# A change to a kernel

A Trainium2 kernel in Tile for eight cores. Each change is traced through the code before it is run; then its result is given, and at the end why.

## The inputs

From the reference program:

~~~python
kernel_name = 'mk_flamingo_gated_d1_seqx_r4_2bcc33'
~~~

The reference program's inputs, by name, type and shape, before any split over the cores:

~~~text
x: bfloat16 [8, 256, 512]
ctx_2048: bfloat16 [8, 256, 512]
mask_Bx1x2048_fk1: bfloat16 [8, 1, 512]
g_xattn: bfloat16 [1]
g_ffn: bfloat16 [1]
L0_xattn_Wq: bfloat16 [256, 256]
L0_xattn_bq: bfloat16 [256]
L0_xattn_Wk: bfloat16 [256, 256]
L0_xattn_bk: bfloat16 [256]
L0_xattn_Wv: bfloat16 [256, 256]
L0_xattn_bv: bfloat16 [256]
L0_ffn_Wr: bfloat16 [32, 512]
L0_ffn_U: bfloat16 [32, 512, 16]
L0_ffn_V: bfloat16 [32, 16, 512]
L0_ffn_attr: bfloat16 [32, 32]
L0_ffn_Wa: bfloat16 [1, 32]
~~~

## The kernel

This version passes the check below.

~~~python
from concourse import bass, mybir
from concourse.libnrt import PhysicalAddress
from concourse.masks import make_identity
from concourse.replica_groups import get_dma_mask_from_physical
import concourse.tile as tile
F32 = mybir.dt.float32
BF16 = mybir.dt.bfloat16
ALU = mybir.AluOpType
ACTF = mybir.ActivationFunctionType
ET = mybir.EngineType
AX = mybir.AxisListType
R8 = ("core_a", "core_b", "hbm")
T = 512
EPS = 1e-5
LIM_K, LIM_Q = 450.0, 200.0
def input_shard_spec():
    return {
        "x": (R8, None, None),
        "ctx_2048": (R8, None, None),
        "mask_Bx1x2048_fk1": (R8, None, None),
    }
def logical_to_phys(logical, node):
    for k in range(128):
        pa = PhysicalAddress.from_phys(k, node_id=node)
        if pa.to_logical() == logical:
            return pa
    raise AssertionError(logical)
def kernel(tc: tile.TileContext, ins: dict, outs: list) -> None:
    nc = tc.nc
    x_d, c_d, m_d = ins["x"], ins["ctx_2048"], ins["mask_Bx1x2048_fk1"]
    out = outs[0]
    V, G, S, P = nc.vector, nc.gpsimd, nc.scalar, nc.tensor
    FG = [(0, 128), (128, 64), (192, 64)]
    with (
        tc.sbuf_pool(name="const", bufs=1) as cp,
        tc.sbuf_pool(name="work", bufs=2) as wp,
        tc.sbuf_pool(name="epool", bufs=12) as ep,
        tc.psum_pool(name="ps_s", bufs=3) as ps_s,
        tc.psum_pool(name="ps_acc", bufs=1) as ps_acc,
        tc.psum_pool(name="ps_w", bufs=1) as ps_w,
    ):
        x_sb = cp.tile([128, 2, T], BF16, name="x_sb")
        ctx_sb = cp.tile([128, 2, T], BF16, name="ctx_sb")
        w_sb = cp.tile([128, 3, 2, 256], BF16, name="w_sb")
        nc.sync.dma_start(out=x_sb[:, 0], in_=x_d[0, 0:128, :])
        S.dma_start(out=x_sb[:, 1], in_=x_d[0, 128:256, :])
        nc.sync.dma_start(out=w_sb[:, 0], in_=ins["L0_xattn_Wk"].rearrange("(a p) c -> p a c", p=128))
        S.dma_start(out=w_sb[:, 1], in_=ins["L0_xattn_Wq"].rearrange("(a p) c -> p a c", p=128))
        nc.sync.dma_start(out=ctx_sb[:], in_=c_d[0].rearrange("(a p) t -> p a t", p=128))
        nc.sync.dma_start(out=w_sb[:, 2], in_=ins["L0_xattn_Wv"].rearrange("(a p) c -> p a c", p=128))
        ident = cp.tile([128, 128], BF16, name="ident")
        ones = cp.tile([128, 128], BF16, name="ones")
        bpad = cp.tile([1, 2, 16, 32], BF16, name="bpad")
        wT = cp.tile([128, 2, 2, 16, 32], BF16, name="wT")
        V.memset(ones[:], 1.0)
        G.affine_select(ident[:], ones[:], [[-1, 128]], ALU.is_equal, 0.0, base=0, channel_multiplier=1)
        V.memset(bpad[:], 0.0)
        V.memset(bpad[:, 0, :, 16:17], 1.0)
        V.memset(bpad[:, 1, :, 17:18], 999424.0)
        V.memset(wT[:], 0.0)
        eps_t = cp.tile([128, 1], F32, name="eps_t")
        V.memset(eps_t[:], EPS)
        ones_t = cp.tile([128, 128], BF16, name="ones_t")
        V.memset(ones_t[:], 1.0 / T)
        bones = cp.tile([128, 4], BF16, name="bones")
        lim = cp.tile([128, 2], F32, name="lim")
        V.memset(lim[:, 0:1], LIM_K)
        V.memset(lim[:, 1:2], LIM_Q)
        mhalf = cp.tile([128, 1], F32, name="mhalf")
        V.memset(mhalf[:], -0.5)
        mone = cp.tile([128, 4], F32, name="mone")
        G.memset(mone[:], -1.0)
        bvb = cp.tile([128, 256], BF16, name="bvb")
        msk = cp.tile([128, 4], BF16, name="msk")
        gg = cp.tile([128, 2], BF16, name="gg")
        for bi, nm in enumerate(("L0_xattn_bk", "L0_xattn_bq")):
            S.dma_start(out=bpad[:, bi, :, 0:16], in_=ins[nm].rearrange("(o h d) -> o h d", o=1, d=16))
        G.dma_start(out=msk[:], in_=m_d[0, 0].rearrange("(p c) -> p c", c=4))
        G.dma_start(out=bvb[:], in_=ins["L0_xattn_bv"].rearrange("(o c) -> o c", o=1).broadcast_to([128, 256]))
        G.dma_start(out=gg[:, 0:1], in_=ins["g_xattn"].rearrange("(o c) -> o c", o=1).broadcast_to([128, 1]))
        G.dma_start(out=gg[:, 1:2], in_=ins["g_ffn"].rearrange("(o c) -> o c", o=1).broadcast_to([128, 1]))
        S.preload_act_table_set("natural_log_exp_and_others")
        wr_sb = cp.tile([32, T], BF16, name="wr_sb")
        nc.sync.dma_start(out=wr_sb[:], in_=ins["L0_ffn_Wr"][:, :])
        attr_sb = cp.tile([32, 32], BF16, name="attr_sb")
        nc.sync.dma_start(out=attr_sb[:], in_=ins["L0_ffn_attr"][:, :])
        wa_sb = cp.tile([32, 1], BF16, name="wa_sb")
        nc.sync.dma_start(out=wa_sb[:], in_=ins["L0_ffn_Wa"].rearrange("o a -> a o"))
        u_sb = cp.tile([128, 32, 64], BF16, name="u_sb")
        v_sb = cp.tile([128, 4, T], BF16, name="v_sb")
        st = cp.tile([128, 2, V.BN_STATS_DIM], F32, name="st")
        mv = cp.tile([128, 2, 2], F32, name="mv")
        rstd = cp.tile([128, 2], F32, name="rstd")
        wvT = cp.tile([128, 2, 256], BF16, name="wvT")
        bias = cp.tile([128, 8], F32, name="bias")
        kT = cp.tile([128, 4, T], BF16, name="kT")
        qT = cp.tile([128, 4, T], BF16, name="qT")
        vaug = cp.tile([128, 4, 16, 17], BF16, name="vaug")
        def w_half(wi, o, pool, tag, act=False):
            pt = pool.tile([128, 2, 128], BF16, name="pt", tag=tag)
            for a in range(2):
                P.transpose(pt[:, a], w_sb[:, wi, o, a * 128 : (a + 1) * 128], ident[:])
            dst = wT[:, wi, :, 8 * o : 8 * o + 8, 0:16]
            src = pt[:].rearrange("p a (h d) -> p a h d", d=16)
            if wi == 0:
                V.tensor_copy(dst, src)
                return
            for a in range(2):
                if act:
                    S.activation(dst[:, a], src[:, a], ACTF.Copy, scale=rstd[:, a : a + 1])
                else:
                    V.tensor_scalar(dst[:, a], src[:, a], rstd[:, a : a + 1], None, ALU.mult)
        def project(i, which, pool, tag, act=False):
            src = ctx_sb if which == 0 else xc
            dst = kT if which == 0 else qT
            pp = pool.tile([128, T], F32, name="pp", tag=tag)
            for a in range(2):
                P.matmul(
                    pp[:],
                    wT[:, which, a].rearrange("p h d -> p (h d)")[:, i * 128 : (i + 1) * 128],
                    src[:, a],
                    start=a == 0,
                    stop=a == 1,
                )
            kq[i, which] = pp
            if act is not None:
                evac_kq(i, which, act)
        kq = {}
        sqk = {}
        okc, okn = {}, {}
        accs = {}
        def square(i, which, eng):
            t = cp.tile([128, T], BF16, name=f"sqk{which}{i}")
            src = (kT if which == 0 else qT)[:, i]
            eng.tensor_tensor(t[:], src, src, ALU.mult)
            sqk[i, which] = t
        def check_norms(i0):
            ch = accs[i0 // 2][:, 272:336].rearrange("p (w i c j) -> p w i c j", w=2, i=2, c=4)
            for w in range(2):
                for i in range(2):
                    for c in range(4):
                        P.matmul(
                            ch[:, w, i, c],
                            sqk[i0 + i, w][:, c * 128 : (c + 1) * 128],
                            bones[:],
                            start=False,
                            stop=True,
                            skip_group_check=True,
                        )
            mx = cp.tile([128, 2], F32, name=f"mx{i0}")
            V.tensor_reduce(mx[:], ch.rearrange("p w i c j -> p w (i c j)"), AX.X, ALU.max)
            okc[i0] = cp.tile([128, 2], BF16, name=f"okc{i0}")
            V.tensor_tensor(okc[i0][:], mx[:], lim[:], ALU.is_le)
        def count_ok(i0):
            cn = accs[i0 // 2][0:1, 336:337]
            for w in range(2):
                P.matmul(
                    cn, okc[i0][:, w : w + 1], ones[:, 0:1], start=False, stop=w == 1, skip_group_check=True
                )
            okn[i0] = cp.tile([1, 1], mybir.dt.int32, name=f"okn{i0}")
            V.tensor_copy(okn[i0][:], cn)
        def evac_kq(i, which, act):
            pp = kq.pop((i, which))
            dst = kT if which == 0 else qT
            o = dst[:, i].rearrange("k (c p) -> k c p", c=4)
            r = pp[:].rearrange("k (p c) -> k c p", c=4)
            b = bias[:, 4 * which + i : 4 * which + i + 1]
            if act == "split":
                S.activation(o[:, 0:2], r[:, 0:2], ACTF.Identity, bias=b)
                V.tensor_scalar(o[:, 2:4], r[:, 2:4], b, None, ALU.add)
            elif act:
                S.activation(o, r, ACTF.Identity, bias=b)
            else:
                V.tensor_scalar(o, r, b, None, ALU.add)
        def v_weights(pool, tag):
            pt = pool.tile([128, 2, 256], BF16, name="ptv", tag=tag)
            for a in range(2):
                for o in range(2):
                    P.transpose(pt[:, a, o * 128 : (o + 1) * 128], w_sb[:, 2, o, a * 128 : (a + 1) * 128], ident[:])
            V.tensor_copy(wvT[:], pt[:])
        bvm = cp.tile([128, 4, 256], BF16, name="bvm")
        def project_v():
            pp = ps_s.tile([128, 4, 256], F32, name="ppv", tag="sp")
            for c in range(4):
                for a in range(2):
                    P.matmul(
                        pp[:, c],
                        ctx_sb[:, a].rearrange("k (p c) -> k c p", c=4)[:, c],
                        wvT[:, a],
                        start=a == 0,
                        stop=a == 1,
                    )
            return pp
        def evac_v(pp):
            for c in range(4):
                V.scalar_tensor_tensor(
                    vaug[:, c, :, 0:16],
                    pp[:, c].rearrange("p (h d) -> p h d", d=16),
                    msk[:, c : c + 1],
                    bvm[:, c].rearrange("p (h d) -> p h d", d=16),
                    ALU.mult,
                    ALU.add,
                )
        tg = cp.tile([128, 2], F32, name="tg")
        itmg = cp.tile([128, 4], F32, name="itmg")
        tmz = cp.tile([128, 4], F32, name="tmz")
        def gates():
            S.activation(tg[:], gg[:], ACTF.Exp, scale=2.0)
            G.tensor_scalar(tg[:], tg[:], 1.0, None, ALU.add)
            G.tensor_tensor(tg[:], tg[:], mone[:, 0:2], ALU.pow)
            G.tensor_scalar(tg[:], tg[:], -2.0, 1.0, ALU.mult, ALU.add)
            G.tensor_scalar(itmg[:], msk[:], tg[:, 0:1], None, ALU.mult)
            G.tensor_scalar(tmz[:], itmg[:], 0.0, 1e-30, ALU.is_equal, ALU.mult)
            G.tensor_tensor(itmg[:], itmg[:], tmz[:], ALU.add)
            G.tensor_tensor(itmg[:], itmg[:], mone[:], ALU.pow)
        xc = cp.tile([128, 2, T], BF16, name="xc")
        xcT = cp.tile([128, 4, 256], BF16, name="xcT")
        wrr = cp.tile([128, 4, 32], BF16, name="wrr")
        wrT = cp.tile([128, 4, 34], BF16, name="wrT")
        G.memset(wrT[:, :, 32], 1.0 / T)
        G.memset(wrT[:, :, 33], -1.0 / T)
        aw = cp.tile([128, 32], F32, name="aw")
        def prep_x():
            pt = ps_w.tile([128, 2, 4, 128], BF16, name="ptx", tag="w")
            for a in range(2):
                for c in range(4):
                    P.transpose(pt[:, a, c], xc[:, a].rearrange("k (p c) -> k c p", c=4)[:, c], ident[:])
            for a in range(2):
                V.tensor_copy(xcT[:, :, a * 128 : (a + 1) * 128], pt[:, a])
        def prep_router():
            pt = accs[0][:, 340:500].rearrange("p (c s) -> p c s", c=5)
            for c in range(4):
                P.matmul(
                    pt[:, c],
                    wr_sb[:].rearrange("k (p c) -> k c p", c=4)[:, c],
                    ident[0:32, 0:32],
                    start=False,
                    stop=True,
                    skip_group_check=True,
                )
            P.matmul(pt[0:32, 4], attr_sb[:], ident[0:32, 0:32], start=False, stop=True, skip_group_check=True)
            V.tensor_copy(wrr[:], pt[:, 0:4])
            atT = cp.tile([32, 32], BF16, name="atT")
            V.tensor_copy(atT[:], pt[0:32, 4])
            war = cp.tile([32, 128], BF16, name="war")
            V.tensor_copy(war[:], wa_sb[:].broadcast_to([32, 128]))
            router_in.extend([war, atT])
        router_in = []
        def prep_attr():
            war, atT = router_in
            pz = accs[1][:, 340:404].rearrange("p (w s) -> p w s", w=2)
            P.matmul(pz[:, 0], war[:], atT[:], start=False, stop=True, skip_group_check=True)
            for c in range(4):
                P.matmul(pz[:, 1], ones_t[:], wrr[:, c], start=False, stop=c == 3, skip_group_check=True)
            awl = cp.tile([128, 32], F32, name="awl")
            V.tensor_copy(awl[:], pz[:, 0])
            V.tensor_tensor(
                wrT[:, :, 0:32], wrr[:], pz[:, 1].unsqueeze(1).broadcast_to([128, 4, 32]), ALU.subtract
            )
            S.activation(aw[:], awl[:], ACTF.Exp, scale=-1.0)
        def router_gate():
            V.tensor_scalar(aw[:], aw[:], 1.0, None, ALU.add)
            V.reciprocal(aw[:], aw[:])
        uc = cp.tile([128, 4, T], BF16, name="uc")
        um = cp.tile([128, T], BF16, name="um")
        def u_view(c):
            return u_sb[:, :, c * 16 : (c + 1) * 16].rearrange("p s r -> p r s")
        um_ps = []
        def prep_um(half):
            if half == 0:
                um_ps.append(ps_w.tile([128, T], F32, name="pm", tag="w"))
            pm = um_ps[0]
            for c in (2 * half, 2 * half + 1):
                P.matmul(pm[:].rearrange("p (r s) -> p r s", r=16), ones_t[:], u_view(c), start=c == 0, stop=c == 3)
            if half == 1:
                V.tensor_copy(um[:], pm[:])
        def prep_u(c):
            G.tensor_tensor(
                uc[:, c].rearrange("p (r s) -> p r s", r=16),
                u_view(c),
                um[:].rearrange("p (r s) -> p r s", r=16),
                ALU.subtract,
            )
        at_t = [cp.tile([128, 4, n], BF16, name=f"at{g}") for g, (lo, n) in enumerate(FG)]
        x2_t = [cp.tile([128, 4, n], BF16, name=f"x2_{g}") for g, (lo, n) in enumerate(FG)]
        sq_t = [cp.tile([128, 4, n], BF16, name=f"sq{g}") for g, (lo, n) in enumerate(FG)]
        GRP = [(0, 0), (0, 64), (1, 0), (2, 0)]
        lands = [cp.tile([128, 8, T * n // 128], BF16, name=f"land{g}") for g, (lo, n) in enumerate(FG)]
        with tc.collective(
            replica_groups=[list(range(8))], shared_outs=[l[:] for l in lands], sems=3
        ) as cc:
            es = {}
            tail = {}
            def burst(n, hold=False, pre=0, pairs=(0, 1)):
                i, c = divmod(n, 4)
                held = None
                for pair in pairs:
                    sp = ps_s.tile([128, 2, T], F32, name="sp", tag="sp")
                    if pair == pairs[0]:
                        for _ in range(pre):
                            P.matmul(sp[:, 0], ident[:], x_sb[:, 0], start=True, stop=True)
                    for jj in range(2):
                        j = pair * 2 + jj
                        P.matmul(
                            sp[:, jj],
                            kT[32 * j : 32 * j + 32, i, c * 128 : (c + 1) * 128],
                            qT[32 * j : 32 * j + 32, i, :],
                            start=True,
                            stop=True,
                        )
                    e = ep.tile([128, 2, T], BF16, name="e")
                    es[n, pair] = e
                    def act(e=e, sp=sp):
                        S.activation(e[:], sp[:], ACTF.Exp, scale=0.25)
                    if hold and pair == 1:
                        held = act
                    else:
                        act()
                return held
            def pv(n, pair, e=None, acc=None):
                i, c = divmod(n, 4)
                first = c == 0 and pair == 0
                if acc is None:
                    if first:
                        accs[i] = ps_acc.tile([128, T], F32, name="acc", tag="acc")
                    acc = accs[i]
                    e = es.pop((n, pair))
                av = acc[:, 0:272].rearrange("p (c h e) -> p c h e", c=4, h=4)
                for jj in range(2):
                    j = pair * 2 + jj
                    for tcn in range(4):
                        P.matmul(
                            av[:, tcn, j],
                            e[:, jj, tcn * 128 : (tcn + 1) * 128],
                            vaug[:, c, 4 * i + j],
                            start=first and jj == 0 and tcn == 0,
                            stop=pair == 1 and c == 3 and jj == 1 and tcn == 3,
                            skip_group_check=True,
                        )
            def normalise(i, last):
                g, off = GRP[i]
                av = accs[i][:, 0:272].rearrange("p (c h e) -> p c h e", c=4, h=4)
                at = at_t[g][:, :, off : off + 64]
                r = wp.tile([128, 4, 4], F32, name="r")
                V.scalar_tensor_tensor(
                    r[:], av[:, :, :, 16], 1e-36, itmg[:].unsqueeze(2).broadcast_to([128, 4, 4]), ALU.max, ALU.mult
                )
                V.reciprocal(r[:], r[:])
                V.tensor_tensor(
                    at.rearrange("p c (h d) -> p c h d", d=16),
                    av[:, :, :, 0:16],
                    r[:].unsqueeze(3).broadcast_to([128, 4, 4, 16]),
                    ALU.mult,
                )
                if i >= 2:
                    add_x(i)
            def add_x(i):
                g, off = GRP[i]
                at, x2, sq = (t[:, :, off : off + 64] for t in (at_t[g], x2_t[g], sq_t[g]))
                E = V if i >= 1 else G
                E.tensor_tensor(x2, at, xcT[:, :, 64 * i : 64 * i + 64], ALU.add)
                E = G if i == 0 else V
                E.tensor_tensor(sq, x2, x2, ALU.mult)
            def exact_max(i0, acc, cur):
                mrow = cp.tile([1, 2, T], BF16, name=f"mrow{i0}")
                for i in range(2):
                    nc.sync.dma_start(
                        out=mrow[:, i].rearrange("o (c p) -> o c p", c=4),
                        in_=m_d[0].rearrange("o (p c) -> o c p", c=4),
                    )
                V.tensor_scalar(mrow[:], mrow[:], 1.0, None, ALU.subtract)
                for j in range(4):
                    nc.sync.dma_start(out=kT[32 * j + 17 : 32 * j + 18, i0 : i0 + 2], in_=mrow[:])
                nm = cp.tile([128, 4, 8], BF16, name=f"nm{i0}")
                mxr = cp.tile([128, 1], F32, name=f"mxr{i0}")
                for h in range(8):
                    i, j = i0 + h // 4, h % 4
                    for c in range(4):
                        sp = ps_w.tile([128, T], F32, name="spm", tag="w")
                        P.matmul(
                            sp[:],
                            qT[32 * j : 32 * j + 32, i, c * 128 : (c + 1) * 128],
                            kT[32 * j : 32 * j + 32, i, :],
                            start=True,
                            stop=True,
                        )
                        V.tensor_reduce(mxr[:], sp[:], AX.X, ALU.max)
                        V.tensor_scalar(nm[:, c, h : h + 1], mxr[:], -1.0, None, ALU.mult)
                nt = ps_w.tile([8, 4, 128], BF16, name="nt", tag="w")
                for c in range(4):
                    P.transpose(nt[:, c], nm[:, c], ident[:])
                nms = cp.tile([8, T], BF16, name=f"nms{i0}")
                V.tensor_copy(nms[:], nt[:].rearrange("h c p -> h (c p)"))
                for h in range(8):
                    i, j = i0 + h // 4, h % 4
                    nc.sync.dma_start(out=qT[32 * j + 16 : 32 * j + 17, i], in_=nms[h : h + 1, :])
                for n in range(4 * i0, max(es)[0] + 1):
                    i, c = divmod(n, 4)
                    for pair in range(2):
                        pending = (n, pair) in es
                        if n > cur and not pending:
                            continue
                        e = es[n, pair] if pending else wp.tile([128, 2, T], BF16, name="er")
                        for jj in range(2):
                            j = pair * 2 + jj
                            sp = ps_w.tile([128, T], F32, name="spr", tag="w")
                            P.matmul(
                                sp[:],
                                kT[32 * j : 32 * j + 32, i, c * 128 : (c + 1) * 128],
                                qT[32 * j : 32 * j + 32, i, :],
                                start=True,
                                stop=True,
                            )
                            sps = wp.tile([128, T], F32, name="sps")
                            V.tensor_copy(sps[:], sp[:])
                            S.activation(e[:, jj], sps[:], ACTF.Exp, scale=0.25)
                        if not pending:
                            pv(n, pair, e=e, acc=acc)
            def guard(i0, cur):
                engines = [ET.PE, ET.DVE, ET.Activation, ET.SP]
                ok = nc.values_load(okn[i0][:], engines=engines, min_val=0, max_val=256)
                with tc.If(ok < 256, preferred_fallthrough_block=False):
                    exact_max(i0, accs.get(i0), cur)
            def ffn(g):
                lo, n = FG[g]
                last = g == 2
                hv = 128 // n
                w = T // hv
                at, x2, sq = at_t[g], x2_t[g], sq_t[g]
                def bank(shape, nm):
                    if last:
                        return ps_s.tile(shape, F32, name=nm, tag="sp")
                    return ps_w.tile(shape, F32, name=nm, tag="w")
                def score(dst, t, rhs, fresh):
                    for c in range(4):
                        for a in range(hv):
                            P.matmul(
                                dst[a * n : a * n + n], t[:, c], rhs(c), start=c == 0 and not fresh, stop=c == 3,
                                skip_group_check=True,
                            )
                def attn_back(dst, start):
                    pw = 128 // hv
                    for a in range(hv):
                        for c in range(4):
                            P.matmul(
                                dst[a * n : a * n + n].rearrange("k (p c) -> k c p", c=4)[:, c],
                                at[:, c],
                                ident[:, a * pw : a * pw + pw],
                                start=start and c == 0,
                                stop=not start and c == 3,
                                skip_group_check=True,
                            )
                def x_back(dst):
                    for a in range(hv):
                        P.matmul(
                            dst[a * n : a * n + n],
                            ident[:, lo % 128 : lo % 128 + n],
                            x_sb[:, lo // 128, a * w : a * w + w],
                            start=True,
                            stop=False,
                            skip_group_check=True,
                        )
                if last:
                    st2 = tail["st2"]
                    stt, sst = st2[:, 0], st2[:, 1]
                    hub = bank([128, T], "hub")[:]
                else:
                    stt = sst = accs[1 + g][:, 408:443]
                sc, ss = stt[:, 0:34], sst[:, 34:35]
                if last:
                    hu = hub[:, 192:448].rearrange("k (m t) -> k m t", m=4)
                score(sc, x2, lambda c: wrT[:, c], not last)
                score(ss, sq, lambda c: ones_t[:, 0:1], not last)
                if not last:
                    scs = wp.tile([128, 35], F32, name=f"scs{g}")
                    V.tensor_copy(scs[:], stt[:, 0:35])
                    sc, ss = scs[:, 0:34], scs[:, 34:35]
                def hidden(hu, ms=range(4)):
                    for m in ms:
                        for c in range(4):
                            P.matmul(
                                hu[:, m],
                                uc[:, c, m * 128 : (m + 1) * 128],
                                x2[:, c],
                                start=c == 0,
                                stop=c == 3,
                            )
                if last:
                    hidden(hu)
                rs = wp.tile([128, 1], F32, name=f"rs{g}")
                vb = wp.tile([128, 1], F32, name=f"vb{g}")
                m8 = wp.tile([128, 8], F32, name=f"m8{g}")
                if last:
                    mm = wp.tile([128, 2], F32, name=f"mm{g}")
                    V.tensor_copy(mm[:], sc[:, 32:34])
                    V.max(m8[:], sc[:, 0:32])
                    V.tensor_scalar(vb[:], mm[:, 0:1], mm[:, 1:2], EPS, ALU.mult, ALU.add)
                    S.activation(rs[:], ss, ACTF.Ln, bias=vb[:])
                    S.activation(rs[:], rs[:], ACTF.Exp, scale=-0.5)
                else:
                    V.tensor_scalar(vb[:], sc[:, 32:33], sc[:, 33:34], EPS, ALU.mult, ALU.add)
                    V.max(m8[:], sc[:, 0:32])
                    V.tensor_tensor(vb[:], vb[:], ss, ALU.add)
                    G.tensor_tensor(rs[:], vb[:], mhalf[:], ALU.pow)
                sc = sc[:, 0:32]
                d = wp.tile([128, 32], F32, name=f"d{g}")
                V.tensor_scalar(d[:], sc, m8[:, 0:1], None, ALU.subtract)
                if not last:
                    yield
                p = wp.tile([128, 32], F32, name=f"p{g}")
                z = wp.tile([128, 1], F32, name=f"z{g}")
                S.activation(p[:], d[:], ACTF.Exp, scale=rs[:], accum_out=z[:])
                yield
                hus = wp.tile([128, 4, n], BF16, name=f"hus{g}")
                if not last:
                    hu = bank([128, 4, n], "hu")[:]
                    hidden(hu)
                if last:
                    V.tensor_copy(hus[:], hu)
                    gx = hub[:, 448 : 448 + n]
                    xa = ps_acc.tile([128, w], F32, name="xa", tag="acc")[:]
                    x_back(xa)
                    attn_back(xa, False)
                    xs = wp.tile([128, w], F32, name=f"xs{g}")
                    S.copy(xs[:], xa)
                mp = wp.tile([128, 4, 32], BF16, name=f"mp{g}")
                s2 = wp.tile([128, 1], F32, name=f"s2{g}")
                ga = wp.tile([128, 1], F32, name=f"ga{g}")
                junk = wp.tile([128, 32], F32, name=f"junk{g}")
                hg = wp.tile([128, 4, n], BF16, name=f"hg{g}")
                V.scalar_tensor_tensor(
                    mp[:],
                    sc.unsqueeze(1).broadcast_to([128, 4, 32]),
                    m8[:, 1:2],
                    p[:].unsqueeze(1).broadcast_to([128, 4, 32]),
                    ALU.is_ge,
                    ALU.mult,
                    accum_out=s2[:],
                )
                def expand(src):
                    P.matmul(
                        gx,
                        src[0:n].rearrange("k q s -> k (q s)"),
                        ident[0:n, 0:n],
                        start=True,
                        stop=True,
                        skip_group_check=True,
                    )
                    V.tensor_tensor(hg[:], gx.unsqueeze(1).broadcast_to([128, 4, n]), hus[:], ALU.mult)
                if last:
                    expand(mp)
                V.scalar_tensor_tensor(junk[:], mp[:, 0], 4.0, aw[:], ALU.mult, ALU.mult, accum_out=ga[:])
                rr = wp.tile([128, 1], F32, name=f"rr{g}")
                co = wp.tile([128, 1], F32, name=f"co{g}")
                rt = wp.tile([128, 1], F32, name=f"rt{g}")
                V.scalar_tensor_tensor(rr[:], z[:], 4e-8, s2[:], ALU.mult, ALU.add)
                V.reciprocal(rr[:], rr[:])
                V.scalar_tensor_tensor(rt[:], rs[:], tg[:, 1:2], rr[:], ALU.mult, ALU.mult)
                V.scalar_tensor_tensor(co[:], ga[:], 0.8, rr[:], ALU.mult, ALU.mult)
                V.scalar_tensor_tensor(co[:], co[:], 3.6, rt[:], ALU.add, ALU.mult)
                if not last:
                    mpc = wp.tile([128, 4, 32], BF16, name=f"mpc{g}")
                    V.tensor_scalar(mpc[:], mp[:], co[:], None, ALU.mult)
                    V.tensor_copy(hus[:], hu)
                    yield
                    gx = bank([128, n], "gx")[:] if g == 0 else tail["st2"][:, 1, 64:128]
                    expand(mpc)
                    yield
                y = bank([128, w], "y")[:]
                yo = wp.tile([128, w], BF16, name=f"yo{g}")
                if not last:
                    x_back(y)
                    attn_back(y, False)
                    yield
                for m in range(4):
                    for a in range(hv):
                        P.matmul(
                            y[a * n : a * n + n],
                            hg[:, m],
                            v_sb[:, m, a * w : a * w + w],
                            start=last and m == 0,
                            stop=m == 3,
                            skip_group_check=True,
                        )
                if last:
                    V.scalar_tensor_tensor(yo[:], y, co[:], xs[:], ALU.mult, ALU.add)
                else:
                    S.copy(yo[:], y)
                send(g, yo)
            def send(g, yo):
                lo, n = FG[g]
                hv = 128 // n
                sem = cc.sems[g]
                for arm in tc.SwitchCoreId([ET.Pool, ET.SP], n=128):
                    base = arm.logical - arm.logical % 8
                    rank = arm.logical % 8
                    pas = [logical_to_phys(base + r, arm.node_id_4) for r in range(8)]
                    masks = [get_dma_mask_from_physical(pa.phys, pas[0].phys) for pa in pas]
                    if rank:
                        cc.remote_dma(
                            lands[g][:, rank],
                            yo[:],
                            remote_sem=sem,
                            pid=pas[0].pnc,
                            routing_id=pas[0].rid,
                            dma_engine_mask=masks[rank],
                        )
                    else:
                        if g == 0:
                            cc.wait_entry_barrier(synchronizes=[l[:] for l in lands])
                        store(g, out[0:1, lo : lo + n, :], yo[:].unsqueeze(1))
                        cc.wait_inc(sem, sum(bin(m).count("1") for m in masks[1:]), acquire=[lands[g][:]])
                        store(g, out[1:8, lo : lo + n, :], lands[g][:, 1:8])
            def store(g, dst, src):
                n = FG[g][1]
                if n == 128:
                    nc.sync.dma_start(out=dst.rearrange("b t h -> t b h"), in_=src)
                    return
                for a in range(2):
                    nc.sync.dma_start(
                        out=dst[:, :, a * 256 : a * 256 + 256].rearrange("b t h -> t b h"),
                        in_=src[a * n : a * n + n],
                    )
            with tc.manual_schedule(engines={ET.PE, ET.DVE, ET.Activation, ET.Pool}):
                warm = ps_w.tile([128, T], F32, name="warm", tag="w")
                def warm_up(k):
                    for _ in range(k):
                        P.matmul(warm[:, 0:128], ones[:], ones[:], start=True, stop=True)
                warm_up(26)
                G.memset(u_sb[:, 0, 0:1], 0.0)
                nc.sync.dma_start(out=u_sb[:], in_=ins["L0_ffn_U"].rearrange("s (p c) r -> p s (c r)", c=4))
                for qq in range(4):
                    nc.sync.dma_start(
                        out=v_sb[32 * qq : 32 * qq + 32],
                        in_=ins["L0_ffn_V"].rearrange("s (m q) h -> q s m h", q=4)[qq],
                    )
                V.bn_stats(st[:, 0], x_sb[:, 0])
                V.bn_stats(st[:, 1], x_sb[:, 1])
                for a in range(2):
                    V.bn_aggr(mv[:, a], st[:, a : a + 1])
                S.activation(rstd[:], mv[:, :, 1], ACTF.Ln, bias=eps_t[:])
                S.activation(rstd[:], rstd[:], ACTF.Exp, scale=-0.5)
                w_half(0, 0, ps_s, "sp")
                for a in range(2):
                    V.tensor_scalar(xc[:, a], x_sb[:, a], mv[:, a, 0:1], None, ALU.subtract)
                w_half(1, 0, ps_s, "sp", act=True)
                warm_up(9)
                project(0, 0, ps_s, "sp", act=None)
                bps = ps_acc.tile([128, 8], F32, name="bps", tag="acc")
                for w in range(2):
                    for n in range(4):
                        P.matmul(
                            bps[:, 4 * w + n : 4 * w + n + 1],
                            bpad[:, w].rearrange("o h d -> o (h d)")[:, n * 128 : (n + 1) * 128],
                            ones[0:1, 0:1],
                            start=True,
                            stop=True,
                        )
                    if w == 0:
                        V.tensor_copy(bias[:, 0:4], bps[:, 0:4])
                        evac_kq(0, 0, False)
                        project(0, 1, ps_s, "sp", act=None)
                    else:
                        S.copy(bias[:, 4:8], bps[:, 4:8])
                        evac_kq(0, 1, True)
                gates()
                v_weights(ps_w, "w")
                for c in range(4):
                    G.tensor_copy(vaug[:, c, :, 16], msk[:, c : c + 1].broadcast_to([128, 16]))
                    V.tensor_scalar(bvm[:, c], bvb[:], msk[:, c : c + 1], None, ALU.mult)
                G.affine_select(bones[:], ones[:, 0:4], [[-32, 4]], ALU.is_ge, 0.0, base=0, channel_multiplier=1)
                G.affine_select(bones[:], bones[:], [[32, 4]], ALU.is_ge, 0.0, base=15, channel_multiplier=-1)
                burst(0)
                ppv = project_v()
                w_half(0, 1, ps_w, "w")
                w_half(1, 1, ps_acc, "acc")
                evac_v(ppv)
                def dummy(k):
                    wd = ps_w.tile([128, T], F32, name="wd", tag="w")
                    for _ in range(k):
                        P.matmul(wd[:], ident[:], x_sb[:, 0], start=True, stop=True)
                gens = {}
                def step(g):
                    def run():
                        if g not in gens:
                            gens[g] = ffn(g)
                        next(gens[g], None)
                    return run
                def proj(i, w):
                    return lambda: project(i, w, ps_w, "w")
                def u(c):
                    return lambda: prep_u(c)
                def sqr(i, w, eng):
                    return lambda: square(i, w, eng)
                def warm_acc(k):
                    def run():
                        for _ in range(k):
                            P.matmul(
                                accs[max(accs)][:, 408:512], ident[:], x_sb[:, 0, 0:104], start=False, stop=True,
                                skip_group_check=True,
                            )
                    return run
                def um_half(h):
                    return lambda: prep_um(h)
                def norm(i):
                    return lambda: normalise(i, i == 3)
                def ax(i):
                    return lambda: add_x(i)
                def count(i0):
                    return lambda: count_ok(i0)
                def fall(i0, cur):
                    return lambda: guard(i0, cur)
                def norms(i0):
                    return lambda: check_norms(i0)
                def b(n, *pairs):
                    return lambda: burst(n, pairs=pairs or (0, 1))
                def av(n, *pairs):
                    def run():
                        for pair in pairs or (0, 1):
                            pv(n, pair)
                    return run
                def held(n):
                    return lambda: tail.update(held=burst(n, hold=True))
                def release():
                    tail.pop("held")()
                def st2():
                    tail["st2"] = ps_s.tile([128, 2, T], F32, name="stt", tag="sp")
                program = [
                    [b(1), proj(1, 0), sqr(0, 0, G), sqr(0, 1, G), sqr(1, 0, G)],
                    [b(2), proj(1, 1), sqr(1, 1, V), av(0)],
                    [b(3), proj(2, 0), sqr(2, 0, G), av(1), prep_router],
                    [b(4), proj(2, 1), sqr(2, 1, G), av(2), norms(0)],
                    [b(5), count(0), proj(3, 0), sqr(3, 0, G), av(3)],
                    [b(6), fall(0, 3), norm(0), proj(3, 1), sqr(3, 1, V), b(7), av(4), prep_attr, um_half(0)],
                    [b(8), av(5), norms(2), um_half(1), u(0), u(1), router_gate],
                    [b(9), count(2), av(6), av(7), norm(1), prep_x, ax(0), ax(1), u(2), u(3)],
                    [fall(2, 7), b(10), step(0), step(0)],
                    [b(11), av(8), av(9)],
                    [b(12), step(0), av(10)],
                    [b(13), av(11), norm(2), step(0)],
                    [b(14), step(1), step(0)],
                    [b(15), step(0), av(12), step(1), av(13), av(14), step(1), av(15), norm(3)],
                    [st2, step(1), step(1), step(2), step(1), step(2)],
                ]
                for slot in program:
                    for f in slot:
                        f()
~~~

## The check

Each version is built for the chip and then run in the instruction-level simulator with its race detector on. The run must end, and the outputs must be finite and agree with the reference within bounds. A version can fail by a data race, a semaphore race, a deadlock, NaN or inf, wrong values, a read of memory that it has not written, or a refusal by the build. The simulator fills memory that was never written with NaN and refuses most reads of bytes that still belong to an earlier tile. Tile gives a tile its slot at its first write; tiles of one tag take their slots in the order in which the code first writes them, while other ready work may be reordered; a deadlock over slots is found when the kernel is built.

## Change 1, to the kernel above

~~~diff
--- before.py
+++ after.py
@@ -34,7 +34,7 @@
     with (
         tc.sbuf_pool(name="const", bufs=1) as cp,
         tc.sbuf_pool(name="work", bufs=2) as wp,
-        tc.sbuf_pool(name="epool", bufs=12) as ep,
+        tc.sbuf_pool(name="epool", bufs=16) as ep,
         tc.psum_pool(name="ps_s", bufs=3) as ps_s,
         tc.psum_pool(name="ps_acc", bufs=1) as ps_acc,
         tc.psum_pool(name="ps_w", bufs=1) as ps_w,
@@ -129,13 +129,25 @@
         sqk = {}
         okc, okn = {}, {}
         accs = {}
+        unopened = set()
+        def acc_of(i):
+            if i not in accs:
+                accs[i] = ps_acc.tile([128, T], F32, name="acc", tag="acc")
+                unopened.add(i)
+            return accs[i]
+        def opens(i):
+            if i in unopened:
+                unopened.remove(i)
+                return True
+            return False
         def square(i, which, eng):
             t = cp.tile([128, T], BF16, name=f"sqk{which}{i}")
             src = (kT if which == 0 else qT)[:, i]
             eng.tensor_tensor(t[:], src, src, ALU.mult)
             sqk[i, which] = t
         def check_norms(i0):
-            ch = accs[i0 // 2][:, 272:336].rearrange("p (w i c j) -> p w i c j", w=2, i=2, c=4)
+            k = i0 // 2
+            ch = acc_of(k)[:, 272:336].rearrange("p (w i c j) -> p w i c j", w=2, i=2, c=4)
             for w in range(2):
                 for i in range(2):
                     for c in range(4):
@@ -143,7 +155,7 @@
                             ch[:, w, i, c],
                             sqk[i0 + i, w][:, c * 128 : (c + 1) * 128],
                             bones[:],
-                            start=False,
+                            start=opens(k),
                             stop=True,
                             skip_group_check=True,
                         )
@@ -228,13 +240,13 @@
             for a in range(2):
                 V.tensor_copy(xcT[:, :, a * 128 : (a + 1) * 128], pt[:, a])
         def prep_router():
-            pt = accs[0][:, 340:500].rearrange("p (c s) -> p c s", c=5)
+            pt = acc_of(0)[:, 340:500].rearrange("p (c s) -> p c s", c=5)
             for c in range(4):
                 P.matmul(
                     pt[:, c],
                     wr_sb[:].rearrange("k (p c) -> k c p", c=4)[:, c],
                     ident[0:32, 0:32],
-                    start=False,
+                    start=opens(0),
                     stop=True,
                     skip_group_check=True,
                 )
@@ -317,15 +329,10 @@
                     else:
                         act()
                 return held
-            def pv(n, pair, e=None, acc=None):
+            def pv(n, pair):
                 i, c = divmod(n, 4)
-                first = c == 0 and pair == 0
-                if acc is None:
-                    if first:
-                        accs[i] = ps_acc.tile([128, T], F32, name="acc", tag="acc")
-                    acc = accs[i]
-                    e = es.pop((n, pair))
-                av = acc[:, 0:272].rearrange("p (c h e) -> p c h e", c=4, h=4)
+                e = es.pop((n, pair))
+                av = acc_of(i)[:, 0:272].rearrange("p (c h e) -> p c h e", c=4, h=4)
                 for jj in range(2):
                     j = pair * 2 + jj
                     for tcn in range(4):
@@ -333,7 +340,7 @@
                             av[:, tcn, j],
                             e[:, jj, tcn * 128 : (tcn + 1) * 128],
                             vaug[:, c, 4 * i + j],
-                            start=first and jj == 0 and tcn == 0,
+                            start=opens(i),
                             stop=pair == 1 and c == 3 and jj == 1 and tcn == 3,
                             skip_group_check=True,
                         )
@@ -361,7 +368,7 @@
                 E.tensor_tensor(x2, at, xcT[:, :, 64 * i : 64 * i + 64], ALU.add)
                 E = G if i == 0 else V
                 E.tensor_tensor(sq, x2, x2, ALU.mult)
-            def exact_max(i0, acc, cur):
+            def exact_max(i0):
                 mrow = cp.tile([1, 2, T], BF16, name=f"mrow{i0}")
                 for i in range(2):
                     nc.sync.dma_start(
@@ -397,10 +404,9 @@
                 for n in range(4 * i0, max(es)[0] + 1):
                     i, c = divmod(n, 4)
                     for pair in range(2):
-                        pending = (n, pair) in es
-                        if n > cur and not pending:
+                        if (n, pair) not in es:
                             continue
-                        e = es[n, pair] if pending else wp.tile([128, 2, T], BF16, name="er")
+                        e = es[n, pair]
                         for jj in range(2):
                             j = pair * 2 + jj
                             sp = ps_w.tile([128, T], F32, name="spr", tag="w")
@@ -414,13 +420,12 @@
                             sps = wp.tile([128, T], F32, name="sps")
                             V.tensor_copy(sps[:], sp[:])
                             S.activation(e[:, jj], sps[:], ACTF.Exp, scale=0.25)
-                        if not pending:
-                            pv(n, pair, e=e, acc=acc)
-            def guard(i0, cur):
+            def guard(i0):
+                assert all((n, pair) in es for n in range(4 * i0, max(es)[0]) for pair in range(2))
                 engines = [ET.PE, ET.DVE, ET.Activation, ET.SP]
                 ok = nc.values_load(okn[i0][:], engines=engines, min_val=0, max_val=256)
                 with tc.If(ok < 256, preferred_fallthrough_block=False):
-                    exact_max(i0, accs.get(i0), cur)
+                    exact_max(i0)
             def ffn(g):
                 lo, n = FG[g]
                 last = g == 2
@@ -708,8 +713,8 @@
                     return lambda: add_x(i)
                 def count(i0):
                     return lambda: count_ok(i0)
-                def fall(i0, cur):
-                    return lambda: guard(i0, cur)
+                def fall(i0):
+                    return lambda: guard(i0)
                 def norms(i0):
                     return lambda: check_norms(i0)
                 def b(n, *pairs):
@@ -727,16 +732,17 @@
                     tail["st2"] = ps_s.tile([128, 2, T], F32, name="stt", tag="sp")
                 program = [
                     [b(1), proj(1, 0), sqr(0, 0, G), sqr(0, 1, G), sqr(1, 0, G)],
-                    [b(2), proj(1, 1), sqr(1, 1, V), av(0)],
-                    [b(3), proj(2, 0), sqr(2, 0, G), av(1), prep_router],
-                    [b(4), proj(2, 1), sqr(2, 1, G), av(2), norms(0)],
-                    [b(5), count(0), proj(3, 0), sqr(3, 0, G), av(3)],
-                    [b(6), fall(0, 3), norm(0), proj(3, 1), sqr(3, 1, V), b(7), av(4), prep_attr, um_half(0)],
-                    [b(8), av(5), norms(2), um_half(1), u(0), u(1), router_gate],
-                    [b(9), count(2), av(6), av(7), norm(1), prep_x, ax(0), ax(1), u(2), u(3)],
-                    [fall(2, 7), b(10), step(0), step(0)],
-                    [b(11), av(8), av(9)],
-                    [b(12), step(0), av(10)],
+                    [b(2), proj(1, 1), sqr(1, 1, V), prep_router],
+                    [b(3), proj(2, 0), sqr(2, 0, G), norms(0)],
+                    [b(4), count(0), proj(2, 1), sqr(2, 1, G), fall(0)],
+                    [b(5), proj(3, 0), sqr(3, 0, G), av(0), av(1), av(2)],
+                    [b(6), proj(3, 1), sqr(3, 1, V), av(3), norm(0)],
+                    [b(7), um_half(0), norms(2), av(4), prep_attr, um_half(1), u(0), u(1), router_gate],
+                    [b(8), count(2), av(5), prep_x, ax(0)],
+                    [b(9), fall(2), av(6), u(2), u(3)],
+                    [b(10), av(7), norm(1), ax(1)],
+                    [b(11), step(0), av(8), step(0)],
+                    [b(12), av(9), step(0), av(10)],
                     [b(13), av(11), norm(2), step(0)],
                     [b(14), step(1), step(0)],
                     [b(15), step(0), av(12), step(1), av(13), av(14), step(1), av(15), norm(3)],
~~~

### Trace

1. The diff, in order.
- Pool `epool`: bufs 12 to 16 (SBUF, tag `e`).
- New `unopened`, `acc_of`, `opens`: lazy creation of the `acc` tile (`ps_acc`, one buffer, one bank) and a one-shot start flag.
- `check_norms`: `acc_of(k)`, `start=opens(k)`, columns 272:336.
- `prep_router`: `acc_of(0)`, `start=opens(0)` on the first four matmuls, columns 340:500.
- `pv`: no `e`/`acc` arguments, `start=opens(i)`, columns 0:272.
- `exact_max`: only pending `e` tiles are rewritten; tile `er` and the inner `pv` go.
- `guard`: a Python assert, no `cur`.
- `program`: slots 2 to 12 reordered.

2. Who first writes each `acc` tile, and which flag does it carry? For `accs[0]` it is `prep_router` in the `b(2)` slot. At c=0 `opens(0)` removes 0 and returns True; c=1..3 and the attr matmul get False. Output `pt[:, 0]` has M=128, so all four quadrants are written. The Trainium skill, PSUM page, says a `first_mm` clears the written bits of the whole 2 KiB bank over the quadrants written. Columns 0:340 are therefore clear. `norms(0)` in the `b(3)` slot gets False 16 times, each time into a fresh four-column block: overwrite. `count(0)` writes column 336: w=0 overwrites, w=1 adds. `av(0)` pair 0, jj 0, tcn 0 gets False and overwrites 17 clear columns; `av(1)` to `av(3)` add. No second clear falls on an open sum.

3. `accs[1]`: `norms(2)` in the `b(7)` slot, k=1. Its first matmul has `sqk[2, 0][:, 0:128]` as stationary operand, M=128, True; the other 15 False. `av(4)` follows and overwrites, `av(5)` to `av(7)` add. `prep_attr` comes after `norms(2)` in the same slot, so `accs[1]` exists; columns 340:404 are clear, and the four-term mean into `pz[:, 1]` starts by overwriting. `accs[2]` and `accs[3]` open in `av(8)` and `av(12)` at their first matmul, M=128. The score columns 408:443 are fresh in each. This agrees on every column.

4. Does the single `acc` slot cycle without waiting on later work? Order of first writes: `bps`, the `w_half(1, 1)` tile, `accs[0]`, `accs[1]`, `accs[2]`, `accs[3]`, `xa`. Before `accs[0]`: the `w_half` evacuations precede `evac_v(ppv)` in code. Before `accs[1]`: the last user of `accs[0]` is `norm(0)`, at the end of the `b(6)` slot, and `count(0)` and the router copies are earlier. Before `accs[2]`: in the slot `[b(11), step(0), av(8), step(0)]` the first `step(0)` scores into `accs[1]` and copies `V.tensor_copy(scs[:], stt[:, 0:35])`; `norm(1)` is in the `b(10)` slot; `count(2)` in `b(8)`. All precede `av(8)`. Before `accs[3]`: `norm(2)` in `b(13)`, first `step(1)` in `b(14)`, then `av(12)`. No use after release, no cycle.

5. Does the `w` slot stay free of interleaving? `um_half(0)` opens `pm`, `um_half(1)` finishes it. Between them stand `norms(2)`, `av(4)`, `prep_attr`, which write only the `acc` bank. `fall(0)` runs after `project(2, 1)` is evacuated; `fall(2)` in the `b(9)` slot follows `prep_x`, whose `ptx` is already copied by V. The first `w` tile of group 0 is `hu`, created in its third step and copied to `hus` in that same step. It closes.

6. Step count of `ffn(0)`: five yields, hence six calls. New program: two in `b(11)`, one each in `b(12)`, `b(13)`, `b(14)`, `b(15)`, six in all. Inputs: `x2_t[0]` comes from `ax(0)` (`b(8)` slot, after `prep_x` and `norm(0)`) and `ax(1)` (`b(10)`, after `norm(1)`). `uc` comes from u(0..3), done by the `b(9)` slot, after `um` in `b(7)`; hidden runs in `b(12)`. `wrT` and `aw` come from `prep_attr` and `router_gate` in `b(7)`. All are written before the read.

7. The exponent ring: 16 tiles are eight bursts. Peak at `b(5)`: bursts 0 to 5, 12 tiles. `av(0)` to `av(2)` free six; after `b(6)` eight are live; after `b(7)` also eight. The 17th tile, burst 8 pair 0, reuses the slot of (0, 0), which `av(0)` read three slots earlier. Twelve buffers would hold the peak too, so the pool does not block. Growth: 4 × 2048 = 8192 bytes, less two `er` buffers of 2048, net 4 KiB per partition; the listed tiles stay far below 208 KiB.

8. Does the guard's assert hold? At `fall(0)` `es` holds bursts 0..4, `max(es)[0]` is 4, range(0, 4) is all present. At `fall(2)` `es` holds 6..9, range(8, 9) needs only 8, present. The last burst, 4 or 9, has both pairs as well. So every emitted burst of the protected group is still unconsumed: `av(0)` stands after `fall(0)`, `av(8)` after `fall(2)`. Skipping the former `pv` repeats loses nothing. Later bursts read the `kT`/`qT` rows that the branch altered.

9. Is the branch condition ready, and are both groups projected? `norms(0)` needs `sqk` for i=0,1: the last is `sqr(1, 1, V)` in `b(2)`. `norms(2)` needs `sqr(3, 1, V)` in `b(6)`, before `b(7)`. `count(0)` and `count(2)` precede their guards, so `okn` exists. PE issues the count before it reaches the guard, V copies it before its own load, and `b(4)` or `b(9)` activations precede the ACT load. No circular wait. `project(1, 1)` and `project(3, 1)` are emitted before the DMAs that write rows 16 and 17.

10. Bank conflicts: `accs[0]` is now written by PE in `norms(0)` while V may still read router columns of the same bank. Tile serialises same-bank pairs of two engines within a tensor, so this costs time only. New operands: no engine changes memory; Pool still sees SBUF only.

11. Weighing. The riskiest new access is `av(0)` accumulating into columns 0:272 without its own start flag; the True from `opens(0)` at `prep_router`'s c=0 matmul, M=128, closes it. The slot handover to `accs[2]` is closed by the `scs` copy before `av(8)`. No fault was found; the forecast is a pass.

Verdict before the run: it passes the check (chance of passing: 88 in 100).

### Result

The version passed the check.

## Why change 1 passed

A near version deadlocked:

~~~text
concourse.bass_interp.DeadlockException: Deadlock detected!
Tile acc_1189 (needed by I-1190, InstMatmult from kernel.py::339) is waiting for a slot of tag 'acc' (without tag= or offset=, a tile's tag is its name) of pool 'ps_acc' (bufs=1); all of that tag's slots are held by acc_816.
If the tiles on a line above must be live at the same time, raise bufs= for their tag or give some of them another tag.
Core 0, ins I-1191, InstMatmult from kernel.py::339 deadlocked waiting for instruction I-1190, InstMatmult from kernel.py::339 to start in instruction I-1191
[cut]
~~~

From that version to this one:

~~~diff
--- before.py
+++ after.py
@@ -507,5 +507,5 @@
                     V.max(m8[:], sc[:, 0:32])
                     V.tensor_tensor(vb[:], vb[:], ss, ALU.add)
-                    V.tensor_tensor(rs[:], vb[:], mhalf[:], ALU.pow)
+                    G.tensor_tensor(rs[:], vb[:], mhalf[:], ALU.pow)
                 sc = sc[:, 0:32]
                 d = wp.tile([128, 32], F32, name=f"d{g}")
@@ -742,5 +742,5 @@
                     [b(9), fall(2), av(6), u(2), u(3)],
                     [b(10), av(7), norm(1), ax(1)],
-                    [b(11), av(8), step(0), step(0)],
+                    [b(11), step(0), av(8), step(0)],
                     [b(12), av(9), step(0), av(10)],
                     [b(13), av(11), norm(2), step(0)],
~~~

The change defers the early `pv` work, most of all `av(0)` to `av(3)`, and moves the first group-0 step next to `av(8)`, so the handover of the single `acc` slot from `accs[1]` to `accs[2]` is where it could most easily have broken. `ps_acc` has `bufs=1`. The first `step(0)` writes its scores with `stt = sst = accs[1 + g][:, 408:443]`, g=0, and reads them out with `V.tensor_copy(scs[:], stt[:, 0:35])`. Afterwards `sc, ss = scs[:, 0:34], scs[:, 34:35]`, so nothing later needs the bank. `[b(11), step(0), av(8), step(0)]` puts this last use before the first write of `accs[2]`.

The near version has `[b(11), av(8), step(0), step(0)]`. Under `tc.manual_schedule` PE keeps that order: `av(8)` waits for the slot, while the score matmuls that must finish before its release stand behind it on PE. The message shows the waiting side: I-1190 waits for a slot of tag 'acc' held by acc_816, and I-1191 waits for I-1190 to start. By the hunk header `@@ -333,7 +340,7 @@`, line 339 is the `P.matmul(` of `pv`. `pv` itself opens only `accs[2]` and `accs[3]`, and every use of `accs[2]` is issued before `av(12)`, so I-1190 is the first matmul of `av(8)` and acc_816 is `accs[1]`. The message names no score matmul; that link comes from the code.

The rule, a slot is reused only after its holder's last use, comes from the message and the code. The `pow` hunk touches no PSUM tile; each hunk alone was not run.

On a chip. No chip run of this version is shown, and a pass in the simulator leaves that open.

The trace in hindsight. Step 4 decided it, by placing the `scs` copy before `av(8)`. Recounted: 16 norm matmuls, five yields and six calls, 16 `e` tiles with a peak of 12, and a net 4096 bytes, all as traced.

Step 5 is false in "which write only the `acc` bank": that holds for PSUM, but `check_norms` also writes `mx` and `okc`, and `prep_attr` writes `awl`, `wrT` and `aw`, all in SBUF. The `w` conclusion stands.

Step 7's "far below 208 KiB" was a guess with no sum; the build's acceptance settles that space suffices, not the margin. Step 4 lists `xa` but does not check its handover; `norm(3)` precedes it in the program.

To carry over. When reordering a manually scheduled program around a one-buffer PSUM tag, check that every later use of the old tile, including scores written into its spare columns by another routine, is issued before the first write of the next tile.
